# Wave-0 second-norm statistics moved partly to ScalarE, with the VectorE fill-in work and the flip order rescheduled

A Trainium2 kernel in raw Bass, reviewed for correctness before it was run.

## The reference

~~~python
import numpy as np
import jax
import jax.numpy as jnp
def _softmax(x, axis=-1):
    return jax.nn.softmax(x, axis=axis)
def _gelu(x):
    return jax.nn.gelu(x, approximate=True)
def _silu(x):
    return jax.nn.silu(x)
def _sigmoid(x):
    return jax.nn.sigmoid(x)
def _layernorm(x, axis=-1, eps=1e-05):
    m = jnp.mean(x, axis=axis, keepdims=True)
    v = jnp.var(x, axis=axis, keepdims=True)
    return (x - m) / jnp.sqrt(v + eps)
def _scatter_add(tgt, idx, src, axis=0):
    return tgt.at[idx].add(src)
def _segment_sum(src, seg, n):
    return jax.ops.segment_sum(src, seg, n)
kernel_name = 'mk_conv_preact_d2_conv_nhwc128_r2_40e1d7'
def setup_inputs(seed: int=0):
    np.random.seed(seed)
    _w = jnp.asarray
    def _rec_inputs():
        import jax
        import jax.numpy as jnp
        _gk = jax.random.key(seed)
        x = -7.109e-05 + 0.9999 * jax.random.normal(jax.random.fold_in(_gk, 1), (16, 64, 128, 64), jnp.float32)
        return x
    x = _rec_inputs()
    def _L0_conv_setup():
        import jax, jax.numpy as jnp
        import numpy as np
        GAMMA = 4
        def _rel_indices(n):
            idx = jnp.arange(n, dtype=jnp.float32)
            d = idx[None, :] - idx[:, None]
            return jnp.stack([d, d * d], axis=-1)
        key = jax.random.key(seed)
        k1, k2, k3, k4 = jax.random.split(key, 4)
        b, w, n, c = (16, 64, 128, 64)
        x = jax.random.normal(k1, (b, w, n, c), dtype=jnp.float32)
        att_std = 0.01
        attention_centers = att_std * jax.random.normal(k2, (GAMMA, 1), dtype=jnp.float32)
        attention_spreads = 1.0 + att_std * jax.random.normal(k3, (GAMMA, 1), dtype=jnp.float32)
        token_proj_n_bias = 0.01 * jax.random.normal(k4, (1, n, 1), dtype=jnp.float32)
        return {'x': x, 'attention_centers': attention_centers, 'attention_spreads': attention_spreads, 'token_proj_n_bias': token_proj_n_bias}
    _L0_conv_all = _L0_conv_setup()
    _L0_conv_in = {k: v for k, v in _L0_conv_all.items() if k in ('attention_centers', 'attention_spreads', 'token_proj_n_bias')}
    del _L0_conv_all
    def _L1_conv_setup():
        import jax, jax.numpy as jnp
        import numpy as np
        B, H, W_DIM, C = (8, 64, 128, 64)
        K = 9
        def conv1d_same(y, W):
            return jax.lax.conv_general_dilated(y, W, window_strides=(1,), padding='SAME', dimension_numbers=('NWC', 'WIO', 'NWC'))
        key = jax.random.key(seed)
        kx, kw = jax.random.split(key)
        x = jax.random.normal(kx, (B, H, W_DIM, C), dtype=jnp.float32)
        W = jax.random.normal(kw, (K, C, C), dtype=jnp.float32) * 0.02
        return {'x': x, 'W': W}
    _L1_conv_all = _L1_conv_setup()
    _L1_conv_in = {k: v for k, v in _L1_conv_all.items() if k in ('W',)}
    del _L1_conv_all
    return {'x': x, 'L0_conv_attention_centers': _L0_conv_in['attention_centers'], 'L0_conv_attention_spreads': _L0_conv_in['attention_spreads'], 'L0_conv_token_proj_n_bias': _L0_conv_in['token_proj_n_bias'], 'L1_conv_W': _L1_conv_in['W']}
def reference(x, L0_conv_attention_centers, L0_conv_attention_spreads, L0_conv_token_proj_n_bias, L1_conv_W):
    import jax
    import jax.numpy as jnp
    def _L0_conv_ref(x, attention_centers, attention_spreads, token_proj_n_bias):
        import jax, jax.numpy as jnp
        import numpy as np
        GAMMA = 4
        def _rel_indices(n):
            idx = jnp.arange(n, dtype=jnp.float32)
            d = idx[None, :] - idx[:, None]
            return jnp.stack([d, d * d], axis=-1)
        b, w, n, c = x.shape
        s = attention_centers.shape[0]
        v = c // s
        pos_proj = -0.5 * jnp.concatenate([-2.0 * attention_centers * attention_spreads, attention_spreads], axis=-1)
        rel = _rel_indices(n)
        pos_score = jnp.einsum('mnd,sd->mns', rel, pos_proj)
        posmap = jax.nn.softmax(pos_score, axis=1)
        xr = x.reshape(b, w, n, v, s)
        out = jnp.einsum('mns,bwnvs->bwmvs', posmap, xr)
        out = out + token_proj_n_bias[None, :, :, :, None]
        return out.reshape(b, w, n, c)
    def _L1_conv_ref(x, W):
        import jax, jax.numpy as jnp
        import numpy as np
        B, H, W_DIM, C = (8, 64, 128, 64)
        K = 9
        def conv1d_same(y, W):
            return jax.lax.conv_general_dilated(y, W, window_strides=(1,), padding='SAME', dimension_numbers=('NWC', 'WIO', 'NWC'))
        rows = jnp.moveaxis(x, 1, 0)
        row0 = rows[0]
        def step(carry, row):
            new = row + jax.nn.relu(conv1d_same(carry, W))
            return (new, new)
        _, outs = jax.lax.scan(step, row0, rows[1:])
        out = jnp.concatenate([row0[None], outs], axis=0)
        return jnp.moveaxis(out, 0, 1)
    def _gn(v, G=32, eps=1e-05):
        B_, H_, W_, C_ = v.shape
        g = v.reshape(B_, H_, W_, G, C_ // G)
        m = jnp.mean(g, axis=(1, 2, 4), keepdims=True)
        s = jnp.var(g, axis=(1, 2, 4), keepdims=True)
        return ((g - m) / jnp.sqrt(s + eps)).reshape(v.shape)
    def _ln_c(v, eps=1e-06):
        m = jnp.mean(v, axis=-1, keepdims=True)
        s = jnp.var(v, axis=-1, keepdims=True)
        return (v - m) / jnp.sqrt(s + eps)
    def _ln_t(v, eps=1e-05):
        m = jnp.mean(v, axis=-1, keepdims=True)
        s = jnp.var(v, axis=-1, keepdims=True)
        return (v - m) / jnp.sqrt(s + eps)
    def _to_tokens(v):
        B_, H_, W_, C_ = v.shape
        return v.reshape(B_, H_ * W_, C_)
    def _from_tokens(t, like):
        return t.reshape(like.shape)
    x = x + _L0_conv_ref(_gn(x), L0_conv_attention_centers, L0_conv_attention_spreads, L0_conv_token_proj_n_bias)
    x = x + _L1_conv_ref(_gn(x), L1_conv_W)
    return x
_drawn_inputs = setup_inputs
def setup_inputs(seed=0):
    import zlib
    import numpy as np
    out = dict(_drawn_inputs(seed))
    spreads = {}
    factors = {'L0_conv_attention_centers': 8.0,
     'L0_conv_attention_spreads': 8.0,
     'L0_conv_token_proj_n_bias': 7.959}
    for name, (base, spread) in spreads.items():
        noise = np.random.default_rng([zlib.crc32(name.encode()), seed]).standard_normal(out[name].shape)
        drawn = base * np.exp(spread * noise) if base else spread * noise
        out[name] = jnp.asarray(drawn.astype(out[name].dtype))
    for name, factor in factors.items():
        out[name] = (out[name] * factor).astype(out[name].dtype)
    return out
~~~

## The kernel before

This version passed the check below.

Parts that the change does not touch are left out, as marked.

~~~python
import math
import concourse.bass as bass
from concourse import mybir
from contextlib import ExitStack
def mix_and_scan_kernel(nc: bass.Bass, x: bass.AP, centers: bass.AP, spreads: bass.AP,
                        token_bias: bass.AP, conv_w: bass.AP, out: bass.AP):
    f32 = mybir.dt.float32
    f32r = mybir.dt.float32r
    i32 = mybir.dt.int32
    ALU = mybir.AluOpType
    ACT = mybir.ActivationFunctionType
    AX = mybir.AxisListType
    B, H, N, C = x.shape
    S = centers.shape[0]
    V = C // S
    K = conv_w.shape[0]
    PAD = (K - 1) // 2
    P = 128
    J = N // 2
    G = 32
    CG = C // G
    EPS = 1e-5
    D = PAD + 1
    EDGE = PAD // 2
    W = B // 2
    NS = 2
    WS = W // NS
    SW = WS * J
    STEPS = 8
    ITERS = H // STEPS
    CH = 4
    CR = H // CH
    CC = CR * C
    HR = CR // 2
    RG = 4
    GROUPS = STEPS // RG
    TU = 2 * CH
    COUNT = H * CG
    BANK = 512
    XB = 3
    x_nat = x.rearrange("b h n c -> n b h c")
    BL = 32
    SP_BLOCKS = 5
    BLOCKS = 8
    out_blocks = out.rearrange("b h (jh jl q) c -> b h jh jl q c", jl=BL, q=2)
    with ExitStack() as ctx:
        def sb(name, shape, dt=f32):
            return ctx.enter_context(nc.sbuf_tensor(name, shape, dt))
        def pb(name, banks=1):
            return ctx.enter_context(nc.psum_tensor(name, [P, banks * 512], f32))
        def sem(name):
            return ctx.enter_context(nc.semaphore(name))
        x1_paired = sb("x1_paired", [P, H * W * J])
        rows = sb("rows", [P, 2, RG, NS, J, WS])
        x_sb = sb("x_sb", [P, 2, H * C])
        xs = sb("xs", [P, 2, S, CR, V])
        wh = sb("wh", [P, D, P], f32r)
        wl = sb("wl", [P, D, P], f32r)
        mix = sb("mix", [P, S, P])
        JP = J + 2 * EDGE
        carry_h = [sb(f"carry_h{s}", [P, JP, WS], f32r) for s in range(NS)]
        carry_l = [sb(f"carry_l{s}", [P, JP, WS], f32r) for s in range(NS)]
        carry = [sb(f"carry{s}", [P, SW]) for s in range(NS)]
        total = [sb(f"total{s}", [P, SW]) for s in range(NS)]
        staged = sb("staged", [P, 2, NS * SW])
        ident = sb("ident", [P, P])
        st1 = sb("st1", [P, 2, G, 3])
        dev = sb("dev", [P, 2, G])
        dev2 = sb("dev2", [P, 2, G])
        std1 = sb("std1", [P, G])
        guess1 = sb("guess1", [P, G])
        square1 = sb("square1", [P, G])
        eps_col = sb("eps_col", [P, 1])
        minus_rstd1 = sb("minus_rstd1", [P, 2, G])
        minus_mean_rstd = sb("minus_mean_rstd", [P, 2, G, CG])
        shift1 = sb("shift1", [P, 2])
        st2 = sb("st2", [P, 2 * CH, 6])
        mv = sb("mv", [P, 2])
        dev_c = sb("dev_c", [P, 1])
        dev_c2 = sb("dev_c2", [P, 1])
        minus_mean2 = sb("minus_mean2", [P, 1])
        var2 = sb("var2", [P, 1])
        rstd2 = sb("rstd2", [P, B])
        shift2 = sb("shift2", [P, B])
        bias_col = sb("bias_col", [P, 1])
        half_power = sb("half_power", [P, 1])
        inv_p = sb("inv_p", [P, P])
        col_avg = sb("col_avg", [P, 1])
        group_avg = sb("group_avg", [P, 2, G, CG])
        w_raw = x1_paired[:, 0:D * P].rearrange("p (d m) -> p d m", d=D)
        at = D * P
        def scratch(n):
            nonlocal at
            at += n
            return x1_paired[:, at - n:at]
        dist = scratch(P)
        dist_i = scratch(P).bitcast(i32)
# ... lines 98 to 145 left out
        var1_in_ps = sem("var1_in_ps")
        std1_ready = sem("std1_ready")
        guess1_ready = sem("guess1_ready")
        square1_ready = sem("square1_ready")
        ratio1_ready = sem("ratio1_ready")
        rstd1_ready = sem("rstd1_ready")
        mean_rstd_ready = sem("mean_rstd_ready")
        shift1_in_ps = sem("shift1_in_ps")
        shift1_ready = sem("shift1_ready")
        xs_ready = sem("xs_ready")
        mix_done = sem("mix_done")
        x1_done = sem("x1_done")
        in_turned = sem("in_turned")
        in_kept = sem("in_kept")
        stats2_done = sem("stats2_done")
        mv_ready = sem("mv_ready")
        mean2_ps = sem("mean2_ps")
        dev_c_ready = sem("dev_c_ready")
        minus_mean2_ready = sem("minus_mean2_ready")
        dev_c2_ready = sem("dev_c2_ready")
        var2_in_ps = sem("var2_in_ps")
        var2_ready = sem("var2_ready")
        rstd2_ready = sem("rstd2_ready")
        shift2_ready = sem("shift2_ready")
        rows_ready = sem("rows_ready")
        conv_done = [sem(f"conv_done{s}") for s in range(NS)]
        carry_ready = [sem(f"carry_ready{s}") for s in range(NS)]
        high_ready = [sem(f"high_ready{s}") for s in range(NS)]
        low_ready = [sem(f"low_ready{s}") for s in range(NS)]
        total_ready = [sem(f"total_ready{s}") for s in range(NS)]
        out_flipped = [sem(f"out_flipped{s}") for s in range(NS)]
        flip_stored = [sem(f"flip_stored{n}") for n in range(2)]
        def x1_unit(wave, b, c, u):
            if wave == 1:
                v = x1_paired[:, bass.ds(b * (H * J) + (c * CR + u * HR) * J, HR * J)]
                return v.rearrange("p (h j) -> p h j", j=J)
            v = x1_paired[:, :].rearrange("p (h w j) -> p h w j", w=W, j=J)
            v = v[:, c * CR + u * HR:c * CR + (u + 1) * HR, bass.ds(b, 1), :]
            return v.rearrange("p h w j -> p h (w j)")
        def x1_chunk(wave, b, c):
            if wave == 1:
                v = x1_paired[:, bass.ds(b * (H * J) + c * CR * J, CR * J)]
                return v.rearrange("p (h j) -> p h j", j=J)
            v = x1_paired[:, :].rearrange("p (h w j) -> p h w j", w=W, j=J)
            return v[:, c * CR:(c + 1) * CR, b, :]
        def x1_rows(wave, it, row, n, b0, nb):
            if wave == 0:
                v = x1_paired[:, bass.ds(it * (STEPS * W * J) + row * W * J, n * W * J)]
                return v.rearrange("p (h w j) -> p h w j", h=n, w=W)[:, :, b0:b0 + nb, :]
            v = x1_paired[:, :].rearrange("p (w h j) -> p h w j", w=W, j=J)
            return v[:, bass.ds(it * STEPS + row, n), b0:b0 + nb, :]
        def buf_of(b):
            return XB - 1 - b % XB
        def flipped_block(wave, h, buf, block):
            q, half, jh = block // 4, block // 2 % 2, block % 2
            at = q * C + half * BL
            dst = out_blocks[wave * W:(wave + 1) * W, bass.ds(h, 1), jh, :, q, half * BL:(half + 1) * BL]
            src = staged[at:at + BL, buf, :].rearrange("p (m jh c) -> p m jh c", jh=2, c=BL)
            return dst.rearrange("m h j c -> (h j) m c"), src[:, :, jh, :]
        def alone(eng, done):
            eng.wait_ge(done, 1)
        def held(eng, n):
            return n if isinstance(n, int) else eng.to_reg(n)
        def is_zero(n):
            return isinstance(n, int) and n == 0
        def is_last(it):
            return isinstance(it, int) and it == ITERS - 1
        block = ctx.enter_context(nc.Block())
        @block.sync
        def _(sp):
            def load_chunk(b, e, c, turned):
                if turned is not None:
                    chunks = held(sp, turned)
                    alone(sp, w_zeroed)
                    sp.wait_ge(in_turned, chunks)
                sp.dma_start(x_bufs[e][:, c * CC:(c + 1) * CC].rearrange("n (h c) -> n h c", c=C),
                             x_nat[:, bass.ds(b, 1), c * CR:(c + 1) * CR, :].rearrange("n b h c -> n (b h) c")
                             ).then_inc(x_loaded[e][c], 16)
            sp.dma_start(att_row[0:1, 0:S], centers.rearrange("s a -> a s")).then_inc(small_loaded, 16)
# ... lines 225 to 236 left out
            for b in range(1, W + 1):
                for c in range(CH):
                    load_chunk(b, buf_of(b), c, None if b < XB else CH * (b - XB) + c + 1)
            for c in range(CH - 1):
                load_chunk(W + 1, 1, c, CH * (W - 1) + c + 1)
            def store_flipped(wave, h, buf):
                rows_flipped = held(sp, wave * H + h + 1)
                alone(sp, w_zeroed)
                for s in range(NS):
                    sp.wait_ge(out_flipped[s], rows_flipped)
                for block in range(BLOCKS if wave == 0 else SP_BLOCKS):
                    dst, src = flipped_block(wave, h, buf, block)
                    sp.dma_start(dst, src).then_inc(flip_stored[buf], 16)
# ... lines 250 to 272 left out
        def _(pool):
# ... lines 274 to 291 left out
            def scale_half(b, e, k, c, m):
                n = b * CH + c
                if m == 0:
                    if c == 0:
                        pool.wait_ge(rstd1_ready, b + 1)
                    if not (isinstance(n, int) and n < 2):
                        pool.wait_ge(mix_done, n - 1)
                heads = slice(2 * m, 2 * m + 2)
                src = x_bufs[e][:, c * CC:(c + 1) * CC].rearrange("p (h v s) -> p h v s", v=V, s=S)[:, :, :, heads]
                nc.gpsimd.tensor_tensor(xs[:, c % 2, heads, :, :].rearrange("p s h v -> p h v s"), src,
                                        minus_rstd1[:, k, m:G:2].unsqueeze(1).unsqueeze(3).to_broadcast([P, CR, V, CG]),
                                        ALU.mult).then_inc(xs_ready, 1)
            def rstd2_of(b):
# ... lines 305 to 318 left out
            def add_carry(wave, it, i, s):
                t = (it + wave * ITERS) * STEPS + i
                pool.wait_ge(carry_ready[s], t + 1)
                if not is_zero(t):
                    pool.wait_ge(out_flipped[s], t)
                nc.gpsimd.tensor_tensor(total[s][:, :].rearrange("p (w j) -> p w j", w=WS),
                                        x1_rows(wave, it, i, 1, s * WS, WS)[:, 0, :, :],
                                        carry[s][:, :].rearrange("p (j w) -> p w j", w=WS),
                                        ALU.add).then_inc(total_ready[s], 1)
            def iteration(wave, it, b, e, prev, more):
                for i in range(STEPS):
                    for s in range(NS):
                        add_carry(wave, it, i, s)
                    if b is not None:
                        prep(b, e, i, prev, more)
            pool.wait_ge(consts, 1)
# ... lines 335 to 355 left out
        def _(act):
            for s in range(S):
                act.wait_ge(score_ready, s + 1)
                nc.scalar.activation(prob[:, s, :], score[:, s, :], ACT.Exp, bias=neg_max[:, s:s + 1],
                                     accum_out=exp_sum[:, s:s + 1]).then_inc(prob_ready, 1)
            def dev2_of(b, halves=1):
                act.wait_ge(dev_ready, b + 1)
                nc.scalar.activation(dev2[:, 0:halves, :], dev[:, 0:halves, :], ACT.Square,
                                     scale=math.sqrt(COUNT // halves)).then_inc(dev2_ready, 1)
            def std1_of(b, halves=1):
                act.wait_ge(var1_in_ps, b + 1)
                act.wait_ge(consts, 1)
                nc.scalar.activation(std1[:, :], var1_ps, ACT.Sqrt, bias=eps_col[:, 0:1],
                                     scale=float(halves) / COUNT).then_inc(std1_ready, 1)
            def square1_of(b, halves=1):
                act.wait_ge(guess1_ready, b + 1)
                nc.scalar.activation(square1[:, :], guess1[:, :], ACT.Square,
                                     scale=math.sqrt(0.5 * halves / COUNT)).then_inc(square1_ready, 1)
            def dev_c2_of(b):
                act.wait_ge(dev_c_ready, b + 1)
                nc.scalar.activation(dev_c2[:, :], dev_c[:, :], ACT.Square).then_inc(dev_c2_ready, 1)
            def shift2_of(b):
                act.wait_ge(rstd2_ready, b + 1)
                act.wait_ge(minus_mean2_ready, b + 1)
                nc.scalar.activation(shift2[:, bass.ds(b, 1)], minus_mean2[:, :], ACT.Copy,
                                     scale=rstd2[:, bass.ds(b, 1)]).then_inc(shift2_ready, 1)
            def keep_in(b, k, wave, bw, c, first, count, free):
                if first == 0:
                    act.wait_ge(shift1_ready, b + 1)
                    chunks = held(act, b * CH + c + 1)
                    alone(act, setup_done)
                    if free is not None:
                        for s in range(NS):
                            act.wait_ge(total_ready[s], free)
                    act.wait_ge(in_turned, chunks)
                dst = x1_chunk(wave, bw, c)
                for r, q in ((0, 0), (0, 1), (1, 0), (1, 1))[first:first + count]:
                    src = ps_in[r * C:(r + 1) * C, :].rearrange("p (k j q) -> p q k j", k=HR, q=2)
                    ins = nc.scalar.activation(dst[q * C:(q + 1) * C, r:CR:2, :], src[:, q, :, :],
                                               ACT.Identity, bias=shift1[r * C:(r + 1) * C, k:k + 1])
                if first + count == 4:
                    ins.then_inc(in_kept, 1)
            def prep(b, e, i, prev, it):
                first = 2 * (i % 2)
                if i < 2 and prev:
                    keep_in(b - 1, 1 - e, 1, it - 1, CH - 1, first, 2, it * STEPS)
                if i >= 2:
                    keep_in(b, e, 1, it, i // 2 - 1, first, 2, it * STEPS + i // 2 * 2)
            def norm_rows(wave, it, g, w):
                t = (it + wave * ITERS) * STEPS + g * RG
                if not (isinstance(t, int) and t < 2 * RG):
                    used = held(act, t - RG)
                    alone(act, setup_done)
                    for s in range(NS):
                        act.wait_ge(carry_ready[s], used)
                b = wave * W + w
                nc.scalar.activation(rows[:, g % 2, :, w // WS, :, w % WS], x1_rows(wave, it, g * RG, RG, w, 1)[:, :, 0, :],
                                     ACT.Identity, scale=rstd2[:, b:b + 1],
                                     bias=shift2[:, b:b + 1]).then_inc(rows_ready, 1)
            def store_flipped(wave, h, buf):
                rows_flipped = held(act, wave * H + h + 1)
                alone(act, setup_done)
                for s in range(NS):
                    act.wait_ge(out_flipped[s], rows_flipped)
                for block in range(SP_BLOCKS, BLOCKS):
                    dst, src = flipped_block(wave, h, buf, block)
                    act.dma_start(dst, src).then_inc(flip_stored[buf], 16)
            def iteration(wave, it, b, e, prev, more):
                first, last = is_zero(it), is_last(it)
                for i in range(STEPS):
                    t = (it + wave * ITERS) * STEPS + i
                    begins = first and i == 0
                    for s in range(NS):
                        if not (last and i == STEPS - 1):
                            act.wait_ge(carry_ready[s], t + 1)
                            nc.scalar.activation(carry_h[s][:, EDGE:EDGE + J, :].rearrange("p j w -> p (j w)"),
                                                 carry[s][:, :],
                                                 ACT.Copy).then_inc(high_ready[s], 1)
                        g = i // RG + 1
                        if not (last and g == GROUPS):
                            norm_rows(wave, it + g // GROUPS, g % GROUPS, (i % RG) * NS + s)
                        if s == 1 and i == 6 and more:
                            std1_of(b + 1)
                        if s == 0 and i == 7 and more:
                            square1_of(b + 1)
                        if b is not None and s == 0 and i == 4 and prev:
                            dev_c2_of(b - 1)
                        if b is not None and s == 1 and i == 6 and prev:
                            shift2_of(b - 1)
                    if wave == 1 and not begins:
                        store_flipped(wave, it * STEPS + i - 1, (i + 1) % 2)
                    if b is not None:
                        prep(b, e, i, prev, it)
                    if i == 5 and more:
                        dev2_of(b + 1)
            dev2_of(0, 2)
            std1_of(0, 2)
            square1_of(0, 2)
            act.wait_ge(setup_done, 1)
            act.wait_ge(bias_loaded, 16)
            for b in range(W):
                if b > 0:
                    keep_in(b - 1, (b - 1) % 2, 0, b - 1, CH - 1, 0, 4, None)
                dev2_of(b + 1)
                keep_in(b, b % 2, 0, b, 0, 0, 4, None)
                if b > 1:
                    shift2_of(b - 2)
                std1_of(b + 1)
                square1_of(b + 1)
                keep_in(b, b % 2, 0, b, 1, 0, 4, None)
                if b > 0:
                    dev_c2_of(b - 1)
                keep_in(b, b % 2, 0, b, 2, 0, 4, None)
            def first_rows(wave, w):
                act.wait_ge(shift2_ready, wave * W + w + 1)
                norm_rows(wave, 0, 0, w)
            for w in range(W - 2):
                first_rows(0, w)
            keep_in(W - 1, 1, 0, W - 1, CH - 1, 0, 4, None)
            shift2_of(W - 2)
            first_rows(0, W - 2)
            dev_c2_of(W - 1)
            shift2_of(W - 1)
            first_rows(0, W - 1)
            for e in range(2):
                iteration(0, e, W + e, e, e > 0, True)
            with act.Fori(1, ITERS // 2 - 1) as pair:
                for e in range(2):
                    iteration(0, 2 * pair + e, 2 * pair + (W + e), e, True, True)
            for e in range(2):
                iteration(0, ITERS - 2 + e, B - 2 + e, e, True, e == 0)
            keep_in(B - 1, 1, 1, W - 1, CH - 1, 0, 4, H)
            for w in range(W - 1):
                first_rows(1, w)
            dev_c2_of(B - 1)
            shift2_of(B - 1)
            first_rows(1, W - 1)
            iteration(1, 0, None, None, False, False)
            with act.Fori(1, ITERS - 1) as it:
                iteration(1, it, None, None, False, False)
            iteration(1, ITERS - 1, None, None, False, False)
            store_flipped(1, H - 1, 1)
        @block.vector
        def _(dve):
            nc.vector.memset(w_raw, 0.0).then_inc(w_zeroed, 1)
            nc.vector.memset(eps_col[:, :], EPS)
            nc.vector.memset(half_power[:, :], -0.5).then_inc(consts, 1)
            nc.vector.memset(ones_row, 1.0)
            nc.vector.memset(inv_p[:, :], 1.0 / P)
            nc.vector.memset(inv_2p, 1.0 / (2 * P)).then_inc(consts, 1)
            nc.vector.memset(col_avg[:, :], 1.0 / P)
            for s in range(NS):
                nc.vector.memset(carry_h[s][:, :, :].bitcast(f32), 0.0).then_inc(high_ready[s], 1)
                nc.vector.memset(carry_l[s][:, :, :].bitcast(f32), 0.0).then_inc(low_ready[s], 1)
            def stats1(b, e, first, count):
                for c in range(CH):
                    dve.wait_ge(x_loaded[e][c], 16 * (b // XB + 1) if isinstance(b, int) and b <= W else 8 * b - 16 + 8 * e)
                v = x_bufs[e].rearrange("p (h m g e) -> p m h e g", m=G // 2, g=2, e=CG)
                for m in range(first, first + count):
                    ins = nc.vector.bn_stats(st1[:, 0, 2 * m:2 * m + 2, :].rearrange("p g k -> p (g k)"),
                                             v[:, m, :, :, :])
                if first + count == G // 2:
                    ins.then_inc(stats1_done, 1)
            def stats1_first(half):
# ... lines 520 to 523 left out
                for m in range(G // 2):
                    ins = nc.vector.bn_stats(st1[:, half, 2 * m:2 * m + 2, :].rearrange("p g k -> p (g k)"),
                                             v[:, m, :, :, :])
                if half == 1:
# ... lines 528 to 560 left out
            def spread(row):
                return row.unsqueeze(1).unsqueeze(3).to_broadcast([P, 2, G, CG])
            def dev_of(b, halves=1):
                dve.wait_ge(mean1_ps, b + 1)
                if not is_zero(b):
                    dve.wait_ge(dev2_ready, b)
                nc.vector.tensor_tensor(dev[:, 0:halves, :], st1[:, 0:halves, :, 1],
# ... lines 568 to 576 left out
            def rstd1_of(b, k):
                dve.wait_ge(ratio1_ready, b + 1)
                if not (isinstance(b, int) and b < 2):
                    dve.wait_ge(xs_ready, 2 * CH * b - 2 * CH)
                nc.vector.scalar_tensor_tensor(minus_rstd1[:, k, :], ratio1, 1.5, guess1[:, :],
                                               ALU.subtract, ALU.mult).then_inc(rstd1_ready, 1)
            def mean_rstd1(b, k):
                dve.wait_ge(rstd1_ready, b + 1)
                nc.vector.tensor_tensor(minus_mean_rstd[:, :, :, :], spread(mean1), spread(minus_rstd1[:, k, :]),
                                        ALU.mult).then_inc(mean_rstd_ready, 1)
            def keep_shift1(b, k):
                dve.wait_ge(shift1_in_ps, b + 1)
                if not (isinstance(b, int) and b < 2):
                    dve.wait_ge(in_kept, CH * b - CH)
                nc.vector.tensor_copy(shift1[:, k:k + 1], shift1_ps).then_inc(shift1_ready, 1)
            def mix_to_x1(b, e, c, ps):
                dve.wait_ge(mix_done, b * CH + c + 1)
                v = x_bufs[e][:, c * CC:(c + 1) * CC].rearrange("p (n s) -> p n s", s=S)
                nc.vector.scalar_tensor_tensor(v, ps[:, :].rearrange("p (s n) -> p n s", s=S),
                                               bias_col[:, 0:1], v, ALU.add, ALU.add).then_inc(x1_done, 1)
            def stats2(b, wave, bw, c, u):
                if c == 0 and u == 0 and not is_zero(b):
                    dve.wait_ge(mv_ready, b)
                dve.wait_ge(in_kept, b * CH + c + 1)
                nc.vector.bn_stats(st2[:, 2 * c + u, :], x1_unit(wave, bw, c, u)).then_inc(stats2_done, 1)
            def moments2(b):
                seen = held(dve, TU * b + TU)
                alone(dve, consts)
                dve.wait_ge(stats2_done, seen)
                nc.vector.bn_aggr(mv[:, :], st2[:, :, :].rearrange("p n k -> p (n k)")).then_inc(mv_ready, 1)
            def deviations2(b, wave):
                dve.wait_ge(mean2_ps, b + 1)
                if not is_zero(b):
                    dve.wait_ge(shift2_ready, b)
                nc.vector.tensor_tensor(dev_c[:, :], mv[:, 0:1], mean2[wave], ALU.subtract).then_inc(dev_c_ready, 1)
                nc.vector.tensor_scalar(minus_mean2[:, :], mean2[wave], -1.0, None,
                                        ALU.mult).then_inc(minus_mean2_ready, 1)
            def variance2(b, wave):
                dve.wait_ge(var2_in_ps, b + 1)
                nc.vector.tensor_scalar(var2[:, :], var2_ps[wave], EPS, None, ALU.add).then_inc(var2_ready, 1)
            def prep(b, e, bw, i, gap, prev, more):
                if i == 0 and gap == 3 and prev:
                    stats2(b - 1, 1, bw - 1, 2, 1)
                if i == 0 and gap == 1 and prev:
                    stats2(b - 1, 1, bw - 1, 2, 0)
                if i == 5 and gap == 3 and more:
                    dev_of(b + 1)
                if i == 2 and gap == 1 and prev:
                    stats2(b - 1, 1, bw - 1, 3, 0)
                if i == 2 and gap == 3 and prev:
                    stats2(b - 1, 1, bw - 1, 3, 1)
                    moments2(b - 1)
                if i in (4, 6) and gap % 2 == 1:
                    stats2(b, 1, bw, (i - 4) // 2, gap // 2)
                if i % 2 == 1 and gap == 3:
                    mix_to_x1(b, e, i // 2, ps_mix)
# ... lines 633 to 636 left out
                if more:
                    if i == 3 and gap < 3:
                        stats1(b + 1, 1 - e, 2 * gap, 2)
                    if i == 4 and gap % 2 == 0:
                        stats1(b + 1, 1 - e, 6 + 3 * gap // 2, 3)
                    if i == 5 and gap < 2:
                        stats1(b + 1, 1 - e, 12 + 2 * gap, 2)
                    if i == 7 and gap == 0:
                        guess1_of(b + 1)
# ... lines 646 to 651 left out
            def finish(b, wave):
                for n in range(4, TU):
                    stats2(b, wave, W - 1, n // 2, n % 2)
                moments2(b)
                deviations2(b, wave)
                variance2(b, wave)
            def flip_out(wave, it, i, s):
                buf = (i + 1) % 2
                h = it * STEPS + i - 1
                if not (wave == 0 and isinstance(h, int) and h < 2):
                    dve.wait_ge(flip_stored[buf], 128 * (wave * H // 2 + it * (STEPS // 2) + (i - 1) // 2))
                nc.vector.transpose(staged[:, buf, s * SW:(s + 1) * SW],
                                    total[s][:, :]).then_inc(out_flipped[s], 1)
            def iteration(wave, it, b, e, prev, more):
                last = is_last(it)
                for i in range(STEPS):
                    t = (it + wave * ITERS) * STEPS + i
                    for s in range(NS):
                        if not is_zero(t):
                            dve.wait_ge(total_ready[s], t)
                        if not (is_zero(it) and i == 0):
                            flip_out(wave, it, i, s)
                        dve.wait_ge(conv_done[s], t + 1)
                        if i % RG == 0:
                            dve.wait_ge(rows_ready, W // RG * t + W)
                        nc.vector.scalar_tensor_tensor(
                            carry[s][:, :], ps_conv[:, s * BANK:s * BANK + SW], 0.0,
                            rows[:, (i // RG) % 2, i % RG, s, :, :].rearrange("p j w -> p (j w)"),
                            ALU.max, ALU.add).then_inc(carry_ready[s], 1)
                        if b is not None:
                            prep(b, e, it, i, 2 * s, prev, more)
                        if not (last and i == STEPS - 1):
                            dve.wait_ge(high_ready[s], t + 2)
                            nc.vector.tensor_tensor(carry_l[s][:, EDGE:EDGE + J, :].rearrange("p j w -> p (j w)"),
                                                    carry[s][:, :],
                                                    carry_h[s][:, EDGE:EDGE + J, :].rearrange("p j w -> p (j w)").bitcast(f32),
                                                    ALU.subtract).then_inc(low_ready[s], 1)
                        if b is not None:
                            prep(b, e, it, i, 2 * s + 1, prev, more)
            def alone_chunk(b, c):
                e = buf_of(b)
                mix_to_x1(b, e, c, (ps_mix, ps_conv)[c % 2])
                nb, ne, nk = b + 1, buf_of(b + 1), (b + 1) % 2
                ahead = b + 2 <= W
                ae = buf_of(b + 2)
                if c == 0:
                    if b == 0:
                        stats1(nb, ne, 0, 9)
                    stats1(nb, ne, 9, 4)
                    if b > 0:
                        stats2(b - 1, 0, b - 1, 2, 0)
                        stats2(b - 1, 0, b - 1, 2, 1)
                    stats1(nb, ne, 13, 3)
                if c == 1:
                    dev_of(nb)
                    if b > 0:
                        stats2(b - 1, 0, b - 1, 3, 0)
                        stats2(b - 1, 0, b - 1, 3, 1)
                        moments2(b - 1)
                if c == 2:
                    stats2(b, 0, b, 0, 0)
                    guess1_of(nb)
                    if b > 0:
                        deviations2(b - 1, 0)
                    stats2(b, 0, b, 0, 1)
                    ratio1_of(nb)
                    if ahead:
                        stats1(b + 2, ae, 0, 1)
                    rstd1_of(nb, nk)
                    if ahead:
                        stats1(b + 2, ae, 1, 3)
                if c == 3:
                    mean_rstd1(nb, nk)
                    if ahead:
                        stats1(b + 2, ae, 4, 3)
                    stats2(b, 0, b, 1, 0)
                    if b > 0:
                        variance2(b - 1, 0)
                    stats2(b, 0, b, 1, 1)
                    keep_shift1(nb, nk)
                    if ahead:
                        stats1(b + 2, ae, 7, 2)
            dev_of(0, 2)
            guess1_of(0)
            ratio1_of(0, 2)
            rstd1_of(0, 0)
            dve.wait_ge(w_loaded, 64)
            nc.vector.tensor_copy(wh[:, :, :], w_raw).then_inc(w_high, 1)
            dve.wait_ge(w_high, 1)
            nc.vector.tensor_tensor(wl[:, :, :], w_raw, wh[:, :, :].bitcast(f32),
                                    ALU.subtract).then_inc(setup_done, 1)
            mean_rstd1(0, 0)
            keep_shift1(0, 0)
            dve.wait_ge(bias_loaded, 16)
            for b in range(W):
                for c in range(CH):
                    alone_chunk(b, c)
# ... lines 749 to 759 left out
            for s in range(NS):
                dve.wait_ge(total_ready[s], H)
                flip_out(0, ITERS, 0, s)
            finish(B - 1, 1)
            iteration(1, 0, None, None, False, False)
# ... lines 765 to 767 left out
            for s in range(NS):
                dve.wait_ge(total_ready[s], 2 * H)
                flip_out(1, ITERS, 0, s)
        @block.tensor
        def _(pe):
# ... lines 773 to 781 left out
            def average(ps, weights, srcs, done):
                for n, v in enumerate(srcs):
                    ins = nc.tensor.matmul(ps, weights, v, start=(n == 0), stop=(n == len(srcs) - 1))
                ins.then_inc(done, 1)
            def mix_half(b, c, m, ps, free):
                n = b * CH + c
                pe.wait_ge(xs_ready, 2 * n + m + 1)
                if m == 0 and free is not None:
                    pe.wait_ge(x1_done, free)
                for s in (2 * m, 2 * m + 1):
                    ins = nc.tensor.matmul(ps[:, s * CR * V:(s + 1) * CR * V], mix[:, s, :],
                                           xs[:, c % 2, s, :, :].rearrange("p h v -> p (h v)"), start=True, stop=True)
                if m == 1:
                    ins.then_inc(mix_done, 1)
            def turn_in(b, e, c):
                n = b * CH + c
                pe.wait_ge(x1_done, n + 1)
                if not is_zero(n):
                    pe.wait_ge(in_kept, n)
                for k in range(HR):
                    at = c * CC + 2 * k * C
                    ins = nc.tensor.transpose(ps_in[:, k * P:(k + 1) * P], x_bufs[e][:, at:at + P], ident[:, :])
# ... lines 804 to 815 left out
            def mean2_of(b, wave):
                pe.wait_ge(mv_ready, b + 1)
                average(mean2[wave], group_avg[:, :, :, :].rearrange("p q g e -> p (q g e)"), [mv[:, 0:1]], mean2_ps)
            def var2_of(b, wave):
                pe.wait_ge(dev_c2_ready, b + 1)
                pe.wait_ge(minus_mean2_ready, b + 1)
                average(var2_ps[wave], group_avg[:, :, :, :].rearrange("p q g e -> p (q g e)"),
                        [mv[:, 1:2], dev_c2[:, :]], var2_in_ps)
            def prep(b, e, i, after, prev, more):
                if after == 1:
# ... lines 826 to 911 left out
_INS = ['x', 'L0_conv_attention_centers', 'L0_conv_attention_spreads', 'L0_conv_token_proj_n_bias', 'L1_conv_W']
_OUTS = [((16, 64, 128, 64), 'float32')]
def kernel(**inputs):
# ... lines 915 to 920 left out
    for name in _INS:
        a = _np.ascontiguousarray(inputs[name])
        arrays[f"in_{name}_dram"] = a
        args.append(nc.dram_tensor(f"in_{name}_dram", a.shape, _mybir.dt.from_np(a.dtype), kind="ExternalInput").ap())
    for i, (shape, dtype) in enumerate(_OUTS):
        dt = _mybir.dt.from_np(_np.dtype(dtype))
        args.append(nc.dram_tensor(f"out_{i}_dram", shape, dt, kind="ExternalOutput").ap())
# ... lines 928 to 931 left out
~~~

## The change

The change takes load off VectorE. For the first eight images, ScalarE produces the first chunk's second-norm statistics: it collects row sums with `accum_out` while it evacuates the chunk. It then sums squared deviations and writes the mean and M2 of count/mean/M2 triples that `bn_aggr` merges with the remaining `bn_stats` slots. The freed VectorE gaps are filled with earlier pieces of the first-norm statistics of image b+2. In the scan, the carry is now produced before the previous row is transposed for output, which shortens the recurrent chain.

~~~diff
--- before.py
+++ after.py
@@ -74,8 +74,9 @@
         minus_rstd1 = sb("minus_rstd1", [P, 2, G])
         minus_mean_rstd = sb("minus_mean_rstd", [P, 2, G, CG])
         shift1 = sb("shift1", [P, 2])
         st2 = sb("st2", [P, 2 * CH, 6])
+        sums2 = sb("sums2", [P, 2])
         mv = sb("mv", [P, 2])
         dev_c = sb("dev_c", [P, 1])
         dev_c2 = sb("dev_c2", [P, 1])
         minus_mean2 = sb("minus_mean2", [P, 1])
@@ -157,8 +158,10 @@
         x1_done = sem("x1_done")
         in_turned = sem("in_turned")
         in_kept = sem("in_kept")
         stats2_done = sem("stats2_done")
+        mean_c_ready = sem("mean_c_ready")
+        squares2_done = sem("squares2_done")
         mv_ready = sem("mv_ready")
         mean2_ps = sem("mean2_ps")
         dev_c_ready = sem("dev_c_ready")
         minus_mean2_ready = sem("minus_mean2_ready")
@@ -378,9 +381,9 @@
                 act.wait_ge(rstd2_ready, b + 1)
                 act.wait_ge(minus_mean2_ready, b + 1)
                 nc.scalar.activation(shift2[:, bass.ds(b, 1)], minus_mean2[:, :], ACT.Copy,
                                      scale=rstd2[:, bass.ds(b, 1)]).then_inc(shift2_ready, 1)
-            def keep_in(b, k, wave, bw, c, first, count, free):
+            def keep_in(b, k, wave, bw, c, first, count, free, sums=None):
                 if first == 0:
                     act.wait_ge(shift1_ready, b + 1)
                     chunks = held(act, b * CH + c + 1)
                     alone(act, setup_done)
@@ -391,11 +394,24 @@
                 dst = x1_chunk(wave, bw, c)
                 for r, q in ((0, 0), (0, 1), (1, 0), (1, 1))[first:first + count]:
                     src = ps_in[r * C:(r + 1) * C, :].rearrange("p (k j q) -> p q k j", k=HR, q=2)
                     ins = nc.scalar.activation(dst[q * C:(q + 1) * C, r:CR:2, :], src[:, q, :, :],
-                                               ACT.Identity, bias=shift1[r * C:(r + 1) * C, k:k + 1])
+                                               ACT.Identity, bias=shift1[r * C:(r + 1) * C, k:k + 1],
+                                               accum_out=None if sums is None else sums[q * C:(q + 1) * C, r:r + 1])
                 if first + count == 4:
                     ins.then_inc(in_kept, 1)
+            def squares2(b):
+                slot = (TU - 1) * (b % 2)
+                act.wait_ge(in_kept, b * CH + 1)
+                if b > 1:
+                    act.wait_ge(mv_ready, b - 1)
+                nc.scalar.activation(st2[:, slot, 1:6:3], sums2[:, :], ACT.Copy,
+                                     scale=1.0 / (HR * J)).then_inc(mean_c_ready, 1)
+                act.wait_ge(mean_c_ready, b + 1)
+                for r in range(2):
+                    nc.scalar.activation(staged[:, r, :], x1_chunk(0, b, 0)[:, r:CR:2, :],
+                                         ACT.Square, scale=-1.0, bias=st2[:, slot, 1 + 3 * r:2 + 3 * r],
+                                         accum_out=st2[:, slot, 2 + 3 * r:3 + 3 * r]).then_inc(squares2_done, 1)
             def prep(b, e, i, prev, it):
                 first = 2 * (i % 2)
                 if i < 2 and prev:
                     keep_in(b - 1, 1 - e, 1, it - 1, CH - 1, first, 2, it * STEPS)
@@ -456,11 +472,14 @@
             for b in range(W):
                 if b > 0:
                     keep_in(b - 1, (b - 1) % 2, 0, b - 1, CH - 1, 0, 4, None)
                 dev2_of(b + 1)
-                keep_in(b, b % 2, 0, b, 0, 0, 4, None)
+                if b > 0:
+                    act.wait_ge(squares2_done, 2 * b)
+                keep_in(b, b % 2, 0, b, 0, 0, 4, None, sums2)
                 if b > 1:
                     shift2_of(b - 2)
+                squares2(b)
                 std1_of(b + 1)
                 square1_of(b + 1)
                 keep_in(b, b % 2, 0, b, 1, 0, 4, None)
                 if b > 0:
@@ -498,8 +517,9 @@
         @block.vector
         def _(dve):
             nc.vector.memset(w_raw, 0.0).then_inc(w_zeroed, 1)
             nc.vector.memset(eps_col[:, :], EPS)
+            nc.vector.memset(st2[:, 0:TU:TU - 1, 0:6:3], HR * J)
             nc.vector.memset(half_power[:, :], -0.5).then_inc(consts, 1)
             nc.vector.memset(ones_row, 1.0)
             nc.vector.memset(inv_p[:, :], 1.0 / P)
             nc.vector.memset(inv_2p, 1.0 / (2 * P)).then_inc(consts, 1)
@@ -593,18 +613,26 @@
                 dve.wait_ge(mix_done, b * CH + c + 1)
                 v = x_bufs[e][:, c * CC:(c + 1) * CC].rearrange("p (n s) -> p n s", s=S)
                 nc.vector.scalar_tensor_tensor(v, ps[:, :].rearrange("p (s n) -> p n s", s=S),
                                                bias_col[:, 0:1], v, ALU.add, ALU.add).then_inc(x1_done, 1)
+            def wave_chunk(b):
+                return 1 if isinstance(b, int) and b < W else 0
             def stats2(b, wave, bw, c, u):
-                if c == 0 and u == 0 and not is_zero(b):
+                if c == wave_chunk(b) and u == 0 and not is_zero(b):
                     dve.wait_ge(mv_ready, b)
                 dve.wait_ge(in_kept, b * CH + c + 1)
-                nc.vector.bn_stats(st2[:, 2 * c + u, :], x1_unit(wave, bw, c, u)).then_inc(stats2_done, 1)
+                nc.vector.bn_stats(st2[:, 2 * c + u - wave_chunk(b), :], x1_unit(wave, bw, c, u)).then_inc(stats2_done, 1)
             def moments2(b):
-                seen = held(dve, TU * b + TU)
+                first, last = 0, TU
+                seen = held(dve, TU * b + TU - 2 * W)
+                if wave_chunk(b):
+                    seen = (TU - 2) * (b + 1)
+                    first, last = b % 2, TU - 1 + b % 2
                 alone(dve, consts)
+                if wave_chunk(b):
+                    dve.wait_ge(squares2_done, 2 * (b + 1))
                 dve.wait_ge(stats2_done, seen)
-                nc.vector.bn_aggr(mv[:, :], st2[:, :, :].rearrange("p n k -> p (n k)")).then_inc(mv_ready, 1)
+                nc.vector.bn_aggr(mv[:, :], st2[:, first:last, :].rearrange("p n k -> p (n k)")).then_inc(mv_ready, 1)
             def deviations2(b, wave):
                 dve.wait_ge(mean2_ps, b + 1)
                 if not is_zero(b):
                     dve.wait_ge(shift2_ready, b)
@@ -666,19 +694,19 @@
                 last = is_last(it)
                 for i in range(STEPS):
                     t = (it + wave * ITERS) * STEPS + i
                     for s in range(NS):
-                        if not is_zero(t):
-                            dve.wait_ge(total_ready[s], t)
-                        if not (is_zero(it) and i == 0):
-                            flip_out(wave, it, i, s)
                         dve.wait_ge(conv_done[s], t + 1)
                         if i % RG == 0:
                             dve.wait_ge(rows_ready, W // RG * t + W)
+                        if not is_zero(t):
+                            dve.wait_ge(total_ready[s], t)
                         nc.vector.scalar_tensor_tensor(
                             carry[s][:, :], ps_conv[:, s * BANK:s * BANK + SW], 0.0,
                             rows[:, (i // RG) % 2, i % RG, s, :, :].rearrange("p j w -> p (j w)"),
                             ALU.max, ALU.add).then_inc(carry_ready[s], 1)
+                        if not (is_zero(it) and i == 0):
+                            flip_out(wave, it, i, s)
                         if b is not None:
                             prep(b, e, it, i, 2 * s, prev, more)
                         if not (last and i == STEPS - 1):
                             dve.wait_ge(high_ready[s], t + 2)
@@ -708,30 +736,30 @@
                         stats2(b - 1, 0, b - 1, 3, 0)
                         stats2(b - 1, 0, b - 1, 3, 1)
                         moments2(b - 1)
                 if c == 2:
-                    stats2(b, 0, b, 0, 0)
+                    if ahead:
+                        stats1(b + 2, ae, 0, 2)
                     guess1_of(nb)
                     if b > 0:
                         deviations2(b - 1, 0)
-                    stats2(b, 0, b, 0, 1)
+                    if ahead:
+                        stats1(b + 2, ae, 2, 2)
                     ratio1_of(nb)
                     if ahead:
-                        stats1(b + 2, ae, 0, 1)
+                        stats1(b + 2, ae, 4, 1)
                     rstd1_of(nb, nk)
                     if ahead:
-                        stats1(b + 2, ae, 1, 3)
+                        stats1(b + 2, ae, 5, 1)
                 if c == 3:
                     mean_rstd1(nb, nk)
                     if ahead:
-                        stats1(b + 2, ae, 4, 3)
+                        stats1(b + 2, ae, 6, 3)
                     stats2(b, 0, b, 1, 0)
                     if b > 0:
                         variance2(b - 1, 0)
                     stats2(b, 0, b, 1, 1)
                     keep_shift1(nb, nk)
-                    if ahead:
-                        stats1(b + 2, ae, 7, 2)
             dev_of(0, 2)
             guess1_of(0)
             ratio1_of(0, 2)
             rstd1_of(0, 0)
~~~

## The check

The check is the build for the chip, then a run in the instruction-level simulator with its race detector on. The run must end, and the outputs must be finite and agree with the reference within bounds. The ways it can end:

A. it passes
B. a data race: two accesses to the same memory (SBUF, PSUM or DRAM) that nothing orders, a PSUM bank conflict among them
C. a semaphore race: a wait that different increments can meet, or an increment or clear that is not ordered with a wait and can change what the wait sees
D. deadlock or hang: instructions wait on each other for ever, whether the build finds the cycle, the simulator stops, or the run times out
E. NaN or inf turns up in an output or on the way
F. wrong values: finite, but they differ from the reference by more than the check allows
G. a read of memory that was never written or still holds another tile's data, or an access out of bounds
H. the build refuses the kernel: no space, an operand or instruction that the hardware rules do not allow, or a check of the builder such as low-precision accumulation
I. the chip stops the program with an error

## The review, before the run

**Second-norm slots (safe).**
- `squares2` writes slot 0 for even b and slot 7 for odd b. `stats2` writes `2*c+u-1`, which is slots 1..6, and `moments2` reads 0:7 or 1:8.
- The memset `st2[:, 0:TU:TU - 1, 0:6:3]` puts 512 in elements 0 and 3 of slots 0 and 7. Each half holds 8 rows × 64 = 512 values, so the count is right.
- The mean is sum/512. M2 is the sum of (mean − x)², the same count-times-variance form that `std1_of` assumes for `st1`.
- Slots 1..6 carry counts of 256, so `bn_aggr` must weight by count.
- Slot reuse: `act.wait_ge(mv_ready, b - 1)` covers the read by `moments2(b-2)`.
- In wave 1, `stats2` overwrites all eight slots, after VectorE has waited for `squares2_done`.

**Counts (safe).** Wave 0 gives 6 `stats2_done` per image, so the wait is 6(b+1). From b = 8 on, 8b+8−16 equals 48+8(b−7). `squares2_done` rises by 2 per image, waited as 2b and 2(b+1).

**`sums2` and `staged` (safe).**
- The four (r, q) pairs write every element of `sums2`. Self-waits on `in_kept`, `mean_c_ready` and `squares2_done` order ScalarE against itself.
- `staged` is scratch only before the scan. `moments2(7)` waits for 16 `squares2_done` ahead of the first flip.

**Flip reorder (safe).** `total_ready[s] >= t` is still waited before the carry is overwritten. The Pool still waits `out_flipped[s] >= t` before it rewrites `total`. The flip needs only stores of older rows, so no cycle appears.

**Build.** `staged[:, r, :]` is [P,512] against an input of [P,8,64]. Element counts agree but shapes do not, and the file elsewhere matches them. By the visible tensors SBUF is nearly full: about 212,736 bytes of the 208 KiB that the Trainium skill's SBUF page leaves usable. `sums2` adds little.

**Deadlock.** `squares2(b)` needs `moments2(b-2)`, one VectorE iteration back. The earlier `stats1(b+2)` waits for loads that depend on turning image b−1, not on `guess1_of(nb)`. No cycle found.

**Least trusted: `st1` in `alone_chunk`, c == 2.**
- `stats1` always writes `st1[:, 0, ...]`, a single buffer, and waits only for `x_loaded`.
- The first-norm variance of nb = b+1 appears to be a TensorE average over the M2 column of `st1` plus `dev2`. That follows from the scales in `dev2_of` and `std1_of`. TensorE can run it only after ScalarE's `dev2_of(nb)`.
- Before the change, the first overwrite for b+2 followed `guess1_of(nb)` and `ratio1_of(nb)`. `guess1_of` appears to wait for `std1`, and `std1_of` waits for `var1_in_ps`, so TensorE had finished reading `st1`.
- Now `stats1(b + 2, ae, 0, 2)` stands ahead of `guess1_of(nb)` and overwrites groups 0..3.
- At b = 0, images 1 and 2 meet here. `dev_of(1)` proves that the mean matmul is done, but says nothing of the variance matmul.
- The only remaining order is `mix_to_x1(b, e, 2, ...)`, which waits `mix_done >= 4b+3`. That helps only if TensorE issues the variance average before mix chunk 2.
- That part of the TensorE program is not shown. Mix chunk 2 needs only `x1_done` of chunk 0 and its scaled input, so it is ready earlier. VectorE also wants it sooner than ScalarE wants the variance, because `std1_of` sits behind `keep_in(b, ..., 0)` and now `squares2(b)`.
- The natural order is therefore mix first and variance second. The overwrite is then an unordered write against a TensorE read.
- A wait on `var1_in_ps >= nb + 1` before that `stats1`, or placing it after `guess1_of(nb)`, would close it.

Chances: A 33%, B 46%, C 2%, D 3%, E 1%, F 6%, G 2%, H 6%, I 1%.

Forecast: B

## The result

The version failed with a data race.

~~~text
RaceCondition: Single-core race (core 0)
WRITE(st1) without proper synchronization with prior op READ(st1) which is DVE instruction #92, but this WRITE is only synchronized with DVE instructions through #90.
Prior Instruction I-5176 : DVE TensorTensor wait:S[dev2_ready]>=1 out=[dt.float32@dev_set:[[64, 128], [1, 32]]] in=[dt.float32@st1_set+1:[[192, 128], [3, 32]], dt.float32@ps_small_set:[[512, 128], [1, 32]]] op=AluOpType.subtract  update:S[dev_ready]++1
Current Instruction I-5183 : DVE BNStats wait:S[x_loaded0_3]>=16 out=[dt.float32@st1_set:[[192, 128], [1, 6]]] in=[dt.float32@x_sb_set:[[8192, 128], [64, 64], [1, 2], [2, 2]]] 
~~~

## The repair

A later version passed the same check. Against the failing version:

~~~diff
--- before.py
+++ after.py
@@ -472,21 +472,21 @@
             for b in range(W):
                 if b > 0:
                     keep_in(b - 1, (b - 1) % 2, 0, b - 1, CH - 1, 0, 4, None)
                 dev2_of(b + 1)
                 if b > 0:
                     act.wait_ge(squares2_done, 2 * b)
                 keep_in(b, b % 2, 0, b, 0, 0, 4, None, sums2)
                 if b > 1:
                     shift2_of(b - 2)
-                squares2(b)
                 std1_of(b + 1)
                 square1_of(b + 1)
+                squares2(b)
                 keep_in(b, b % 2, 0, b, 1, 0, 4, None)
                 if b > 0:
                     dev_c2_of(b - 1)
                 keep_in(b, b % 2, 0, b, 2, 0, 4, None)
             def first_rows(wave, w):
                 act.wait_ge(shift2_ready, wave * W + w + 1)
                 norm_rows(wave, 0, 0, w)
             for w in range(W - 2):
                 first_rows(0, w)
@@ -731,25 +731,23 @@
                         stats2(b - 1, 0, b - 1, 2, 1)
                     stats1(nb, ne, 13, 3)
                 if c == 1:
                     dev_of(nb)
                     if b > 0:
                         stats2(b - 1, 0, b - 1, 3, 0)
                         stats2(b - 1, 0, b - 1, 3, 1)
                         moments2(b - 1)
                 if c == 2:
-                    if ahead:
-                        stats1(b + 2, ae, 0, 2)
-                    guess1_of(nb)
                     if b > 0:
                         deviations2(b - 1, 0)
+                    guess1_of(nb)
                     if ahead:
-                        stats1(b + 2, ae, 2, 2)
+                        stats1(b + 2, ae, 0, 4)
                     ratio1_of(nb)
                     if ahead:
                         stats1(b + 2, ae, 4, 1)
                     rstd1_of(nb, nk)
                     if ahead:
                         stats1(b + 2, ae, 5, 1)
                 if c == 3:
                     mean_rstd1(nb, nk)
                     if ahead:
~~~

## Which parts matter

Each of these was run through the same check:

- only the part of the repair at lines 481 to 484 (from `squares2(b)`) of the failing version: failed with a data race, as before
- only the part of the repair at lines 740 to 746 (from `if ahead:`) of the failing version: passed the check

## Why

**The pair of accesses.** The prior access is `dev_of` for image 1. It waits for `dev2_ready` at 1, and `dev_of(b)` waits `dve.wait_ge(dev2_ready, b)`. It subtracts from `st1[:, 0:halves, :, 1]`, the mean elements of each group. It is issued as `dev_of(nb)` in `alone_chunk(0, 1)`.

The current access is the first `bn_stats` of `stats1(b + 2, ae, 0, 2)` in `alone_chunk(0, 2)`. There `ae` is `buf_of(2)`, which is 0, and this matches the wait on `x_loaded0_3` at 16. It writes elements 0 to 5 of `st1`, which are groups 0 and 1, and so overwrites means that `dev_of(1)` reads. `stats1` always writes half 0, so there is no second buffer.

**Why the message says #90.** The VectorE order at b = 0 is as follows:
- sixteen `bn_stats` of image 1, the last of which carries `stats1_done`;
- `mix_to_x1` of chunk 1;
- `dev_of(1)`;
- `mix_to_x1` of chunk 2;
- the `bn_stats` of image 2.

With `dev_of(1)` as #92, and if separate waits take no number, the chunk 1 `mix_to_x1` is #91 and the last `bn_stats` of image 1 is #90. `dev_of` waits for `mean1_ps`, which the mean average on TensorE raises. If that average waits for `stats1_done`, VectorE has evidence of completion up to exactly #90.

After that come the `mix_done` wait and the `x_loaded` waits. By the message, neither proves #91 or #92. Both accesses are on VectorE, and the check does not accept program order within the engine.

**Why the earlier order passed.** `guess1_of(nb)` used to stand ahead of every `stats1(b + 2, ...)`. `dev_ready` releases `dev2_of`, and `std1_of` waits for `var1_in_ps`. That the variance average waits for `dev2_ready`, and `guess1_of` for `std1_ready`, is inferred. Through that chain VectorE learns that `dev_of(nb)` has finished. The change put the first `stats1` in front of it.

**The repair.** The part at lines 740 to 746 passes alone. Its effective lines put `guess1_of(nb)` before a merged `stats1(b + 2, ae, 0, 4)`. No new wait is needed, and on the waits inferred above the order is a real one through semaphores, so this is a cure and not a silencing of the check.

The same part moves `deviations2(b - 1, 0)` ahead of `guess1_of(nb)`. That call is skipped at b = 0, where the reported race lies, so it cannot be what removes that report. The move was not run by itself.

The move of `squares2(b)` behind `square1_of(b + 1)` fails alone with a data race, as before, and is not needed. It lets ScalarE produce `std1` sooner for the waiting `guess1_of`, which is a matter of timing. `sums2`, the `st2` slots, the scratch use of `staged` and the flip reorder all remain in the passing version and play no part.

**Not settled.** The run stopped at one pair. Whether TensorE's variance average, if it reads `st1`, also raced with the same write is not reported. If that average waits for `dev2_ready`, a write ordered after it would have been ordered after #92 too, and the message says that it was not. The repair would order that read as well, if `guess1_of` waits for `std1_ready` as inferred, since `std1_of` waits for `var1_in_ps`. Whether `stats1` could stay early with a VectorE wait on `dev_ready` at `nb + 1` was not run; such a wait would say nothing about a TensorE read of `st1`.

## On a chip

For the reported pair, harm looks unlikely: the Trainium skill's SBUF and VectorE pages do not measure a same-engine write after read, but its PSUM page calls the VectorE queue strict FIFO, and `mix_to_x1` of chunk 2 stands between the reader and the writer. If TensorE's variance average still had to read `st1`, the early overwrite could give wrong group variances in silence; no run reported that read.

## The review in hindsight

The forecast letter was right. The deciding step was to compare where the first `stats1(b + 2, ...)` stood before and after the change, and to see that it now runs "ahead of `guess1_of(nb)`" while `st1` has a single buffer. The trip b = 0 and the cure "placing it after `guess1_of(nb)`" were right too.

What it missed is a reader. The review named TensorE's variance average. The tool named VectorE's own `dev_of(1)`. The step "`dev_of(1)` proves that the mean matmul is done" is true but treats `dev_of` only as a waiter, yet its printed operand `st1[:, 0:halves, :, 1]` makes it a reader of the very elements overwritten.

The review noted self-waits that "order ScalarE against itself" and did not put the same question to VectorE. That question too rests on the issue order on TensorE: a variance average that waits for `dev2_ready` and stands ahead of mix chunk 2 would have let the `mix_done` wait cover `dev_of(1)`. The message, which stops at #90, therefore agrees with "mix first and variance second" if the average has that wait.

## What to carry to other kernels

When work is moved up past a call that waits, list what that wait proved, including the completion of earlier instructions on the same engine. For a single-buffered tile, check the new first write against every earlier reader, and count the engine's own reads among them. This race detector wants a wait or an explicit drain even between two conflicting VectorE instructions, so a long way round through other engines may be the only order there is. Putting the write back behind the call that closes that path was enough to pass the check here.
